# A change to a kernel

A Trainium2 kernel in raw Bass. Each change is traced through the code before it is run; then its result is given, and at the end why.

## The inputs

From the reference program:

~~~python
kernel_name = 'mk_adaln_d2_jaxref_r8_5ba522'
~~~

The reference program's inputs, by name, type and shape:

~~~text
L0_attn_x: float32 [2, 1024, 128]
L0_attn_w_qkv: float32 [384, 128]
L0_attn_b_qkv: float32 [384]
L0_attn_w_lepe: float32 [128, 1, 3]
L0_attn_b_lepe: float32 [128]
L0_ffn_wqkv: float32 [2, 128, 1536]
L0_ffn_q_scale: float32 [2, 64]
L0_ffn_k_scale: float32 [2, 64]
L0_ffn_wo: float32 [2, 512, 128]
L0_ffn_ln_g: float32 [2, 128]
L0_ffn_ln_b: float32 [2, 128]
L0_ffn_w1: float32 [2, 128, 682]
L0_ffn_b1: float32 [2, 682]
L0_ffn_w2: float32 [2, 341, 128]
L0_ffn_b2: float32 [2, 128]
L0_c: float32 [2, 128]
L0_wmod: float32 [128, 768]
L1_attn_Wq: float32 [128, 128]
L1_attn_bq: float32 [128]
L1_attn_Wk: float32 [128, 128]
L1_attn_bk: float32 [128]
L1_attn_Wv: float32 [128, 128]
L1_attn_bv: float32 [128]
L1_attn_gamma: float32 [128]
L1_attn_beta: float32 [128]
L1_ffn_Wg: float32 [4, 128, 4]
L1_ffn_bg: float32 [4, 4]
L1_ffn_W1: float32 [4, 128, 512]
L1_ffn_b1: float32 [4, 512]
L1_ffn_W2: float32 [4, 512, 128]
L1_ffn_b2: float32 [4, 128]
L1_c: float32 [2, 128]
L1_wmod: float32 [128, 768]
~~~

## The kernel

This version passes the check below. Parts that the changes do not touch are left out, as marked.

~~~python
from contextlib import ExitStack, contextmanager
import numpy as np
import concourse.bass as bass
import concourse.mybir as mybir
F32 = mybir.dt.float32
BF16 = mybir.dt.bfloat16
F32R = mybir.dt.float32r
ALU = mybir.AluOpType
ACT = mybir.ActivationFunctionType
AX = mybir.AxisListType
P = 128
BATCH, SEQ, DIM = 2, 1024, 128
TOK = BATCH * SEQ
CHUNK = 512
CHUNKS = TOK // CHUNK
TILES = TOK // P
SEQ_TILES = SEQ // P
# ... lines 18 to 34 left out
ROUNDS, EXPERTS, FF = 4, 4, 512
FF_TILES = FF // P
def high_part(dve, dst, src):
    return dve.tensor_copy(dst, src)
def low_part(dve, dst, src, high):
    return dve.tensor_tensor(dst, src, high.bitcast(F32), ALU.subtract)
# ... lines 41 to 86 left out
    before = nc.snapshot_sems()
# ... lines 88 to 94 left out
def prologue(nc, k, A):
# ... lines 96 to 100 left out
    with ctx:
# ... lines 102 to 116 left out
        def _(act):
            act.dma_start(k.x[:, :], A["x"]).then_inc(loaded, 16)
            act.wait_ge(c_in, 16)
            act.activation(e[:, :], k.c[:, :], ACT.Exp, scale=-1.0).then_inc(exps, 1)
# ... lines 121 to 151 left out
LN_SEMS = ("mean", "centred", "squared", "var", "rooted", "inverse", "spread", "scaled", "shifted")
def layer_norm(nc, k, tag, src, dst, scale, shift, residual=None, names=sems, aside=None):
    mean, centred, squared, var, rooted, inverse, spread, scaled, shifted = names(nc, *(f"{tag}_{n}" for n in LN_SEMS))
    ctx = ExitStack()
    with ctx:
# ... lines 157 to 193 left out
        def _(act):
            def square(c):
                act.wait_ge(centred, c + 1)
                act.activation(sq[:, at[c]], d[:, at[c]], ACT.Square).then_inc(squared, 1)
            def root(c):
                act.wait_ge(var, c + 1)
                act.activation(dev[:, tiles[c]], var_bank[c], ACT.Sqrt, bias=k.eps[:, 0:1]).then_inc(rooted, 1)
            def add_shift(c):
                act.wait_ge(scaled, c + 1)
                act.activation(dst[:, at[c]], d[:, at[c]], ACT.Identity, bias=shift(c * CHUNK // SEQ))\
                   .then_inc(shifted, 1)
            square(0)
            for c in range(CHUNKS):
                if c + 1 < CHUNKS:
                    square(c + 1)
                root(c)
                if c:
                    add_shift(c - 1)
            add_shift(CHUNKS - 1)
        @block.vector
        def _(dve):
            def centre(c):
                dve.wait_ge(mean, c + 1)
                dve.tensor_tensor(d[:, at[c]], src[:, at[c]], k.psum[:, c, :], ALU.subtract).then_inc(centred, 1)
# ... lines 218 to 220 left out
            def rescale(c):
                dve.wait_ge(spread, c + 1)
                dve.scalar_tensor_tensor(d[:, at[c]], d[:, at[c]], scale(c * CHUNK // SEQ), spread_bank[c],
                                         ALU.mult, ALU.mult).then_inc(scaled, 1)
# ... lines 225 to 233 left out
            if residual:
                x, gate = residual
                for c in range(CHUNKS):
                    dve.wait_ge(shifted, c + 1)
                    dve.scalar_tensor_tensor(x[:, at[c]], dst[:, at[c]], gate(c * CHUNK // SEQ), x[:, at[c]],
                                             ALU.mult, ALU.add)
class OperandRing:
    BLOCKS = (((0, 1, 4), (2, 3), (5,)), ((0, 2, 5), (1, 3), (4,)))
    def __init__(self, nc, k, tag, ctx):
# ... lines 243 to 245 left out
        self.part = [ctx.enter_context(nc.sbuf_tensor(f"{tag}_{n}", [P, 2, TOK], BF16)) for n in ("hi", "mid", "lo")]
# ... lines 247 to 273 left out
def project_heads(nc, k, tag, h, A, rotary, operands):
    (w_in, projected, drained, floored, exped, feature, swapped, swap_drained, cosined, sined, operand, hi_done,
# ... lines 276 to 281 left out
    with ctx:
# ... lines 283 to 354 left out
        def _(act):
# ... lines 356 to 358 left out
            def exp_low(s):
                act.wait_ge(floored, s + 1)
                act.activation(tmp[:, s, :], tmp[:, s, :], ACT.Exp).then_inc(exped, 1)
# ... lines 362 to 393 left out
        def _(dve):
# ... lines 395 to 409 left out
            def less_hi(s):
                dve.wait_ge(hi_done, s + 1)
                dve.tensor_tensor(val[:, s, :], val[:, s, :], of(part[0], s), ALU.subtract).then_inc(rest1, 1)
# ... lines 413 to 431 left out
        def _(pool):
            operands.clear(pool)
            def feature_sum(s):
                pool.wait_ge(exped, s + 1)
# ... lines 436 to 440 left out
            def lo(s):
                pool.wait_ge(mid_done, s + 1)
                pool.tensor_tensor(of(part[2], s), val[:, s, :], of(part[1], s), ALU.subtract).then_inc(lo_done, 1)
# ... lines 444 to 450 left out
def attention(nc, k, tag, scale, causal, operands, pool_aside=None):
# ... lines 452 to 460 left out
    STEPS = 2 * SEQ_TILES
# ... lines 462 to 466 left out
    with ctx:
# ... lines 468 to 512 left out
        def _(sp):
# ... lines 514 to 536 left out
            for it in range(UNITS):
# ... lines 538 to 540 left out
                if it + RING < UNITS:
                    sp.wait_ge(exp_done, GROUP * STEPS * (it + 1))
# ... lines 543 to 549 left out
        def _(pe):
# ... lines 551 to 554 left out
            def maximum(m, half):
                it, p, j, t = max_at(m)
                if half == 0:
                    buf = claim(("max", m))
                    if m % (2 * STEPS) == 0:
# ... lines 560 to 581 left out
            def score(g, i):
                it, half, t = g // STEPS, g // SEQ_TILES % 2, g % SEQ_TILES
# ... lines 584 to 590 left out
            def values(g):
                it, half, t = g // STEPS, g // SEQ_TILES % 2, g % SEQ_TILES
                r = it % RING
                pe.wait_ge(exp_done, GROUP * (g + 1))
                if g % STEPS == 0:
# ... lines 596 to 629 left out
            for g in range(LAST):
                it, half = g // STEPS, g // SEQ_TILES % 2
# ... lines 632 to 644 left out
        def _(act):
# ... lines 646 to 648 left out
            for g in range(LAST):
                for i, h in enumerate(heads_of(g)):
# ... lines 651 to 654 left out
                    act.activation(probs[:, g % PB, h, :], st_bank[e % 3], ACT.Exp, scale=scale).then_inc(exp_done, 1)
# ... lines 656 to 659 left out
        def _(dve):
            def maximum(m):
# ... lines 662 to 665 left out
                if (m + 1) % (2 * SEQ_TILES) == 0:
# ... lines 667 to 671 left out
                    dve.tensor_tensor(neg_parts[:, at, :, 1, :], neg[:, at, :, :], neg_parts[:, at, :, 0, :], ALU.subtract)\
# ... lines 673 to 700 left out
        def _(pool):
# ... lines 702 to 725 left out
            def mask(it, t):
                g = it * STEPS + (t if t < 4 else SEQ_TILES + t)
                pool.wait_ge(exp_done, GROUP * (g + 1))
                if it * SEQ_TILES + t >= 2:
                    back = it * SEQ_TILES + t - 2
                    bit, bt = back // SEQ_TILES, back % SEQ_TILES
                    pool.wait_ge(pv_done, bit * STEPS + (bt if bt < 4 else SEQ_TILES + bt) + 1)
# ... lines 733 to 737 left out
            if pool_aside is not None:
                pool_aside(pool)
            for it in range(UNITS):
                if it + 1 < UNITS:
                    if it:
                        pool.wait_ge(pv_done, it * STEPS)
# ... lines 744 to 843 left out
def shift_tokens(dve, s, done=None):
# ... lines 845 to 850 left out
    if done is not None:
        last.then_inc(done, 1)
LAYER_WEIGHTS = 3
def window_layer(nc, k, s, prologue, l):
# ... lines 855 to 858 left out
    with (rearmed(nc, *(f"{n}_{l}" for n in (
# ... lines 860 to 1030 left out
        def _(act):
# ... lines 1032 to 1038 left out
            def square(i, which, bank, ready, reduced, done):
                act.wait_ge(ready, i + 1)
                if i:
                    act.wait_ge(reduced, i)
                act.activation(sq[:, which, :], bank, ACT.Square).then_inc(done, 1)
            def root(c):
                act.wait_ge(q_reduced, 4 * c + 4)
                act.wait_ge(k_reduced, 4 * c + 4)
                at = stat[:, 4 * c:4 * c + 4, :, :]
                act.activation(at, at, ACT.Sqrt).then_inc(rooted, 1)
# ... lines 1049 to 1067 left out
            def exp(u):
# ... lines 1069 to 1071 left out
                for e in range(2):
                    for j in range(2):
                        act.activation(pr[:, u % 3, e, j, :], s_banks[:, e, j, :], ACT.Exp,
# ... lines 1075 to 1086 left out
            for n in range(SLOTS):
                if n % 4 == 0 and 4 <= n < TILES + 4:
                    root(n // 4 - 1)
# ... lines 1090 to 1094 left out
                if n < TILES:
                    square(n, 0, q_bank, q_ready, q_reduced, q_squared)
# ... lines 1097 to 1100 left out
                if n < TILES:
                    square(n, 1, k_bank, k_ready, k_reduced, k_squared)
# ... lines 1103 to 1253 left out
def geglu(nc, k, s, l, upcoming):
    NT = len(HID_TILES)
    with (rearmed(nc, *(f"ffn_{n}_{l}" for n in ("h_high", "h_split", "a", "g", "gelu", "gated", "out", "added"))) as
# ... lines 1257 to 1268 left out
        def _(pe):
# ... lines 1270 to 1273 left out
            def up(c):
                pe.wait_ge(split, c + 1)
                for i, m in enumerate(HID_TILES):
                    if c:
                        pe.wait_ge(gelu_done, NT * (c - 1) + i + 1)
                    up_product(c, i, m, HID).then_inc(g_ready, 1)
                for i, m in enumerate(HID_TILES):
                    if c:
                        pe.wait_ge(gated, NT * (c - 1) + i + 1)
                    up_product(c, i, m, 0).then_inc(a_ready, 1)
            def down(c):
                pe.wait_ge(gated, NT * (c + 1))
                if c >= 2:
                    pe.wait_ge(added, c - 1)
                for i, m in enumerate(HID_TILES):
                    last = pe.matmul(k.psum[:, 6 + c % 2, :], s.w2[0:m, i, :], hid[0:m, c % 2, i, :],
                                     start=i == 0, stop=i == NT - 1)
                last.then_inc(out_ready, 1)
            up(0)
            for c in range(CHUNKS):
                if c + 1 < CHUNKS:
                    up(c + 1)
                down(c)
# ... lines 1297 to 1341 left out
class ChunkNorm:
    def __init__(self, nc, k, tag, src, dst, room, banks, scale, shift):
# ... lines 1344 to 1348 left out
        (self.mean, self.centred, self.squared, self.var, self.rooted, self.inverse, self.spread, self.scaled,
         self.shifted) = sems(nc, *(f"{tag}_{n}" for n in LN_SEMS))
# ... lines 1351 to 1353 left out
    def centre(self, dve, c):
        dve.wait_ge(self.mean, c + 1)
        dve.tensor_tensor(self.d[:, self.at[c]], self.src[:, self.at[c]], self.bank[c], ALU.subtract)\
           .then_inc(self.centred, 1)
    def square(self, act, c):
        act.wait_ge(self.centred, c + 1)
        act.activation(self.sq[:, self.at[c]], self.d[:, self.at[c]], ACT.Square).then_inc(self.squared, 1)
# ... lines 1361 to 1367 left out
    def root(self, act, c):
        act.wait_ge(self.var, c + 1)
        act.activation(self.dev[:, self.tiles[c]], self.bank[c][:, 0:4], ACT.Sqrt, bias=self.k.eps[:, 0:1])\
           .then_inc(self.rooted, 1)
# ... lines 1372 to 1381 left out
    def rescale(self, dve, c):
        dve.wait_ge(self.spread, c + 1)
        dve.scalar_tensor_tensor(self.d[:, self.at[c]], self.d[:, self.at[c]], self.scale(c * CHUNK // SEQ),
                                 self.bank[c], ALU.mult, ALU.mult).then_inc(self.scaled, 1)
    def add_shift(self, act, c):
        act.wait_ge(self.scaled, c + 1)
        act.activation(self.dst[:, self.at[c]], self.d[:, self.at[c]], ACT.Identity,
                       bias=self.shift(c * CHUNK // SEQ)).then_inc(self.shifted, 1)
def heads_and_experts(nc, k, A, part, h, store):
    with ExitStack() as ctx:
# ... lines 1392 to 1395 left out
        centred_x, square = sb("centred_x", [P, TOK]), sb("square", [P, TOK])
# ... lines 1397 to 1407 left out
        hidden = sb("hidden", [P, 2, FF_TILES, CHUNK])
        hidden_high = sb("hidden_high", [P, 2, FF_TILES, CHUNK], F32R)
        hidden_low = sb("hidden_low", [P, 2, FF_TILES, CHUNK], F32R)
# ... lines 1411 to 1418 left out
        ex = sb("exp", [P, TILES, EXPERTS])
# ... lines 1420 to 1428 left out
        z = square[:, :].rearrange("p (t c) -> p t c", c=DIM)
        room = (centred_x, square, deviation, inverse)
        banks = [4, 5, 6, 7]
        n3 = ChunkNorm(nc, k, "ln3", h, h, room, banks, lambda b: norm[:, 0:1], lambda b: norm[:, 1:2])
        n4 = ChunkNorm(nc, k, "ln4", k.x, cur, room, banks, part(1, 4), part(1, 3))
        PER_ROUND = CHUNKS * EXPERTS
        STEPS = ROUNDS * PER_ROUND
        GATES = 2 * ROUNDS
        LOWS = FF_TILES - 1
# ... lines 1438 to 1440 left out
        weights_loaded, norm_loaded, small_loaded = sems(nc, "moe_w_loaded", "moe_norm_loaded", "moe_small_loaded")
        (cleared, compared, guarded, turned, h_added, x_added, first_high, first_split, w1_split, w2_split, w_split,
         logits, logits_read, shifted, exped, chain, weights_ready, weights_turned, rows_done, rows_stored, up_done, gelu_done,
         down_done, weighted, added, cur_high_done, cur_split, high_first, high_rest, low_done, low_last, finished,
         stored) = sems(
            nc, *(f"moe_{n}" for n in (
                "z_cleared", "z_compared", "z_guarded", "z_turned", "h_added", "x_added", "first_cur_high",
                "first_cur_split", "w1_high", "w2_high", "w_split", "logits", "logits_read", "shifted", "exp",
                "gate_chain", "weights", "weights_turned", "rows", "rows_stored", "up", "gelu", "down", "weighted",
                "added", "cur_high", "cur_split", "hidden_high_first", "hidden_high_rest", "hidden_low",
                "hidden_low_last", "finished", "stored")))
        def place(n):
            return n // PER_ROUND, n // EXPERTS % CHUNKS, n % EXPERTS
        def gate_after(n):
            g = n // 8 + 1
            return g if n % 8 == 1 and 1 <= g < GATES else None
        def tiles_of(g):
            return slice(HALF_TILES * (g % 2), HALF_TILES * (g % 2 + 1))
        def chunk_in(i, lag):
            return i - lag if 0 <= i - lag < CHUNKS else None
        PERIODS = CHUNKS + 4
        with nc.Block() as block:
            @block.sync
            def _(sp):
                z_rows = k.z.rearrange("b h (n q) d -> (b h n) (q d)", q=DIM // HEAD_DIM)
                z_rows = z_rows.rearrange("(t p) c -> p t c", p=P)
                for c in range(CHUNKS):
                    sp.dma_start(raw[:, tiles[c], :], z_rows[:, tiles[c], :]).then_inc(z_loaded[c], 16)
                sp.dma_start(norm[:, :], A["norm_cols"]).then_inc(norm_loaded, 16)
                sp.dma_start(w1[:, :, :], A["moe_w1"]).then_inc(weights_loaded, 16)
                sp.dma_start(w2[:, :, :, :], A["moe_w2"]).then_inc(weights_loaded, 16)
                sp.dma_start(b1[:, :, :], A["moe_b1"]).then_inc(small_loaded, 16)
                sp.dma_start(b2[:, :], A["moe_b2"]).then_inc(small_loaded, 16)
                sp.dma_start(wg[:, :, :], A["moe_wg"]).then_inc(small_loaded, 16)
                sp.dma_start(bg[:, :, :], A["moe_bg"]).then_inc(small_loaded, 16)
                for n in range(STEPS):
                    g, c, e = n // 8, n // EXPERTS % 2, n % EXPERTS
                    if n % 8 == 0:
                        sp.wait_ge(rows_done, g + 1)
                        sp.dma_start(k.gate_rows[g].rearrange("e (t i) -> t e i", i=P), rows[:, g % 2, :])\
                          .then_inc(rows_stored, 16)
                        sp.wait_ge(rows_stored, 16 * (g + 1))
                    if n >= SPREADS:
                        sp.wait_ge(weighted, n - SPREADS + 1)
                    at = slice(c * CHUNK, (c + 1) * CHUNK)
                    sp.dma_start(spread_w[:, n % SPREADS, :], k.gate_rows[g, e, at].partition_broadcast(P))\
                      .then_inc(spread_loaded[n % SPREADS], 16)
                for c in range(CHUNKS):
                    sp.wait_ge(finished, c + 1)
                    sp.dma_start(store[:, cols[c]], k.x[:, cols[c]]).then_inc(stored, 16)
                sp.wait_ge(stored, 16 * CHUNKS)
            @block.tensor
            def _(pe):
                def turn(c):
                    pe.wait_ge(guarded, c + 1)
                    for t in range(4):
                        last = pe.transpose(n3.bank[c][:, t * P:(t + 1) * P], z[:, 4 * c + t, :], k.ident[:, :])
                    last.then_inc(turned, 1)
                def up(n):
                    r, c, e = place(n)
                    if e == 0 and r == 0:
                        pe.wait_ge(first_split, c + 1)
                    if e == 0 and r > 0:
                        pe.wait_ge(cur_split, CHUNKS * (r - 1) + c + 1)
                    if n == 0:
                        pe.wait_ge(w_split, 1)
                    for f in range(FF_TILES):
                        if n:
                            pe.wait_ge(gelu_done, FF_TILES * (n - 1) + f + 1)
                        w = slice(f * P, (f + 1) * P)
                        matmul_split(pe, k.psum[:, f, :], w1_high[:, e, w], w1_low[:, e, w], cur_high[:, cols[c]],
                                     cur_low[:, cols[c]]).then_inc(up_done, 1)
                def down(n):
                    e = n % EXPERTS
# ... lines 1515 to 1521 stand in the diff
                        if f < LOWS:
                            pe.wait_ge(low_done, LOWS * n + f + 1)
                        else:
                            pe.wait_ge(low_last, n + 1)
                        last = matmul_split(pe, k.psum[:, OUT_BANKS[n % 3], :], w2_high[:, e, f, :],
                                            w2_low[:, e, f, :], hidden_high[:, n % 2, f, :], hidden_low[:, n % 2, f, :],
                                            start=f == 0, stop=f == FF_TILES - 1)
                    last.then_inc(down_done, 1)
                def gate_logits(g):
                    r, half = g // 2, g % 2
                    if r:
                        pe.wait_ge(added, PER_ROUND * (r - 1) + 8 * (half + 1))
                    else:
                        pe.wait_ge(n4.shifted, 2 * half + 2)
                    if g:
                        pe.wait_ge(rows_done, g)
                    else:
                        pe.wait_ge(small_loaded, 16 * 4)
                        pe.wait_ge(n4.scaled, 3)
                    for t in range(HALF_TILES * half, HALF_TILES * (half + 1)):
                        last = pe.matmul(k.psum[:, 6, t * EXPERTS:(t + 1) * EXPERTS], cur[:, t * P:(t + 1) * P],
                                         wg[:, r, :], start=True, stop=True)
                    last.then_inc(logits, 1)
                def turn_weights(g):
                    pe.wait_ge(weights_ready, g + 1)
                    pe.matmul(k.psum[0:W_ROWS, 6, 0:P], weight[:, tiles_of(g), :].rearrange("p t e -> p (t e)"),
                              k.ident[:, :], start=True, stop=True).then_inc(weights_turned, 1)
                for i in range(PERIODS):
                    c = chunk_in(i, 3)
                    if c is not None:
                        n4.variance(pe, c)
                    c = chunk_in(i, 1)
                    if c is not None:
                        n3.variance(pe, c)
                    c = chunk_in(i, 0)
                    if c is not None:
                        turn(c)
                    c = chunk_in(i, 3)
                    if c is not None:
                        n4.spread_inverse(pe, c)
                    c = chunk_in(i, 2)
                    if c is not None:
                        pe.wait_ge(x_added, c + 1)
                        n4.average(pe, c)
                    c = chunk_in(i, 1)
                    if c is not None:
                        n3.spread_inverse(pe, c)
                    c = chunk_in(i, 0)
                    if c is not None:
                        pe.wait_ge(h_added, c + 1)
# ... lines 1572 to 1585 stand in the diff
                    g = gate_after(n)
                    if g:
                        gate_logits(g)
            @block.scalar
            def _(act):
                def take_rows(g):
                    act.wait_ge(weights_turned, g + 1)
# ... lines 1593 to 1623 stand in the diff
                        act.wait_ge(low_last, n - 1)
                    for f in range(FF_TILES):
                        act.wait_ge(up_done, FF_TILES * n + f + 1)
                        act.activation(hidden[:, n % 2, f, :], k.psum[:, f, :], ACT.Gelu_apprx_tanh,
                                       bias=b1[:, e, f:f + 1]).then_inc(gelu_done, 1)
                    if n >= 2:
                        act.wait_ge(down_done, n - 1)
                    for f in range(1, FF_TILES):
# ... lines 1632 to 1643 stand in the diff
            def _(pool):
                def add_term(n):
                    at = cols[n // EXPERTS % CHUNKS]
                    pool.wait_ge(weighted, n + 1)
# ... lines 1648 to 1653 stand in the diff
                pool.wait_ge(w1_split, 1)
                low_part(pool, w1_low[:, :, :], w1[:, :, :], w1_high[:, :, :]).then_inc(w_split, 1)
                pool.tensor_copy(w2_high[:, :, :, :], w2[:, :, :, :]).then_inc(w2_split, 1)
                for c in range(CHUNKS):
                    pool.wait_ge(first_high, c + 1)
                    low_part(pool, cur_low[:, cols[c]], cur[:, cols[c]], cur_high[:, cols[c]]).then_inc(first_split, 1)
# ... lines 1660 to 1673 stand in the diff
                def link(ins):
                    count[0] += 1
                    ins.then_inc(chain, 1)
                    dve.wait_ge(chain, count[0])
                def compare(c):
                    dve.wait_ge(z_loaded[c], 16)
                    dve.tensor_tensor(same[:, tiles[c], :], raw[:, tiles[c], :], raw[:, tiles[c], :], ALU.is_equal)\
                       .then_inc(compared, 1)
                def guard(c):
                    dve.wait_ge(compared, c + 1)
                    dve.wait_ge(cleared, 1)
                    dve.copy_predicated(z[:, tiles[c], :], same[:, tiles[c], :].bitcast(mybir.dt.uint32),
                                        raw[:, tiles[c], :]).then_inc(guarded, 1)
                def add_head(c):
                    dve.wait_ge(turned, c + 1)
                    dve.tensor_tensor(h[:, cols[c]], h[:, cols[c]], n3.bank[c], ALU.add).then_inc(h_added, 1)
                def add_x(c):
                    dve.wait_ge(n3.shifted, c + 1)
                    dve.scalar_tensor_tensor(k.x[:, cols[c]], h[:, cols[c]], part(1, 2)(c * CHUNK // SEQ),
                                             k.x[:, cols[c]], ALU.mult, ALU.add).then_inc(x_added, 1)
                def first_cast(c):
                    dve.wait_ge(n4.shifted, c + 1)
                    high_part(dve, cur_high[:, cols[c]], cur[:, cols[c]]).then_inc(first_high, 1)
                def cast_first(i):
                    if i >= 2:
                        dve.wait_ge(down_done, i - 1)
                    dve.wait_ge(gelu_done, FF_TILES * i + 1)
                    high_part(dve, hidden_high[:, i % 2, 0, :], hidden[:, i % 2, 0, :]).then_inc(high_first, 1)
                def lower_hidden(i):
                    for f in range(LOWS):
                        if f == 0:
                            dve.wait_ge(high_first, i + 1)
                        else:
                            dve.wait_ge(high_rest, LOWS * i + f)
                        low_part(dve, hidden_low[:, i % 2, f, :], hidden[:, i % 2, f, :], hidden_high[:, i % 2, f, :])\
                            .then_inc(low_done, 1)
                def weigh(i):
                    dve.wait_ge(down_done, i + 1)
                    dve.wait_ge(spread_loaded[i % SPREADS], 16 * (i // SPREADS + 1))
                    if i >= 2:
                        dve.wait_ge(added, i - 1)
                    dve.scalar_tensor_tensor(term[:, i % 2, :], k.psum[:, OUT_BANKS[i % 3], :],
                                             b2[:, i % EXPERTS:i % EXPERTS + 1], spread_w[:, i % SPREADS, :],
                                             ALU.add, ALU.mult).then_inc(weighted, 1)
                def split_cur(q, done):
                    c = q % CHUNKS
                    dve.wait_ge(added, done)
                    high_part(dve, cur_high[:, cols[c]], cur[:, cols[c]]).then_inc(cur_high_done, 1)
                    dve.wait_ge(cur_high_done, q + 1)
                    low_part(dve, cur_low[:, cols[c]], cur[:, cols[c]], cur_high[:, cols[c]]).then_inc(cur_split, 1)
                def finish(c):
                    dve.wait_ge(added, STEPS - PER_ROUND + EXPERTS * (c + 1))
                    dve.scalar_tensor_tensor(k.x[:, cols[c]], cur[:, cols[c]], part(1, 5)(c * CHUNK // SEQ),
                                             k.x[:, cols[c]], ALU.mult, ALU.add).then_inc(finished, 1)
                def shift_logits(g):
                    r, these, n = g // 2, tiles_of(g), HALF_TILES
                    dve.wait_ge(logits, g + 1)
                    bias = bg[:, r, :].unsqueeze(1).broadcast_to([P, n, EXPERTS])
                    at = slice(these.start * EXPERTS, these.stop * EXPERTS)
                    dve.tensor_tensor(logit[:, these, :], k.psum[:, 6, at].rearrange("p (t e) -> p t e", e=EXPERTS),
                                      bias, ALU.add).then_inc(logits_read, 1)
                    dve.wait_ge(logits_read, g + 1)
                    link(dve.tensor_reduce(top[:, these], logit[:, these, :], AX.X, ALU.max))
                    dve.tensor_tensor(ex[:, these, :], logit[:, these, :],
                                      top[:, these].unsqueeze(2).broadcast_to([P, n, EXPERTS]), ALU.subtract)\
                       .then_inc(shifted, 1)
                    for e in range(EXPERTS):
                        dve.memset(rank[:, these, e:e + 1], float(EXPERTS - 1 - e)).then_inc(chain, 1)
                        count[0] += 1
                def rank_logits(g, d):
                    these, m = tiles_of(g), EXPERTS - d
                    link(dve.tensor_tensor(wins[:, these, 0:m], logit[:, these, 0:m], logit[:, these, d:EXPERTS], ALU.is_ge))
                    link(dve.tensor_tensor(rank[:, these, d:EXPERTS], rank[:, these, d:EXPERTS], wins[:, these, 0:m], ALU.add))
                    link(dve.tensor_tensor(rank[:, these, 0:m], rank[:, these, 0:m], wins[:, these, 0:m], ALU.subtract))
                def keep_two(g):
                    these = tiles_of(g)
                    link(dve.tensor_scalar(rank[:, these, :], rank[:, these, :], 2.0, None, ALU.is_lt))
                def normalise(g):
                    these = tiles_of(g)
                    dve.wait_ge(exped, g + 1)
                    link(dve.tensor_tensor(ex[:, these, :], ex[:, these, :], rank[:, these, :], ALU.mult))
                    link(dve.tensor_reduce(total[:, these], ex[:, these, :], AX.X, ALU.add))
                    link(dve.reciprocal(total[:, these], total[:, these]))
                    if g >= 2:
                        dve.wait_ge(weights_turned, g - 1)
                    dve.tensor_tensor(weight[:, these, :], ex[:, these, :],
                                      total[:, these].unsqueeze(2).broadcast_to([P, HALF_TILES, EXPERTS]), ALU.mult)\
                       .then_inc(weights_ready, 1)
                for i in range(PERIODS):
                    c = chunk_in(i, 4)
                    if c is not None:
                        n4.rescale(dve, c)
                    c = chunk_in(i, 3)
                    if c is not None:
                        n4.centre(dve, c)
                    c = chunk_in(i, 2)
                    if c is not None:
                        if c == 0:
                            dve.wait_ge(norm_loaded, 16)
                        n3.rescale(dve, c)
                    c = chunk_in(i, 1)
                    if c is not None:
                        n3.centre(dve, c)
                    c = chunk_in(i, 0)
                    if c is not None:
                        compare(c)
                        guard(c)
                    c = chunk_in(i, 4)
                    if c is not None:
                        first_cast(c)
                    c = chunk_in(i, 3)
                    if c is not None:
                        n4.invert(dve, c)
                    c = chunk_in(i, 2)
                    if c is not None:
                        add_x(c)
                    c = chunk_in(i, 1)
                    if c is not None:
                        n3.invert(dve, c)
# ... lines 1793 to 1806 stand in the diff
                        weigh(i - 1)
                    if i + 1 < STEPS:
                        lower_hidden(i + 1)
                    if i % EXPERTS == 2 and i > EXPERTS:
                        q = i // EXPERTS - 1
                        if q < CHUNKS * (ROUNDS - 1):
                            split_cur(q, EXPERTS * (q + 1))
                        else:
                            finish(q % CHUNKS)
                    g = gate_after(i - 1)
                    if g:
                        shift_logits(g)
                        rank_logits(g, 1)
                    g = gate_after(i - 2)
                    if g:
# ... lines 1822 to 1827 stand in the diff
    k = Core()
    k.A = A
    with ExitStack() as ctx:
        def sb(name, shape, dt=F32):
            return ctx.enter_context(nc.sbuf_tensor(name, shape, dt))
        k.x = sb("x_ch", [P, TOK])
        k.ident = sb("ident", [P, P])
        k.ident_bf = sb("ident_bf", [P, P], BF16)
        k.ones_mean = sb("ones_mean_sb", [P, P])
        k.c = sb("c_cols", [P, 2 * BATCH])
        k.eps = sb("eps", [P, 1])
        k.mod = sb("mod", [P, 2, 6, BATCH])
        k.psum = ctx.enter_context(nc.psum_tensor("psum", [P, 8, 512], F32))
        k.parts = nc.dram_tensor("qk_parts", (2, BATCH, GROUPS, 2, TERMS, HEAD_DIM, 2, SEQ), BF16).ap()
        k.z = nc.dram_tensor("z_heads", (BATCH, HEADS, SEQ, HEAD_DIM), F32).ap()
        k.gate_rows = nc.dram_tensor("gate_rows", (2 * ROUNDS, EXPERTS, TOK // 2), F32).ap()
        prologue(nc, k, A)
        m = k.mod
        def part(l, i):
            return lambda b: m[:, l, i, b:b + 1]
        with scope(nc), ExitStack() as a:
            k.v_ch = a.enter_context(nc.sbuf_tensor("v_ch0", [P, TOK], F32))
            k.v_tok = a.enter_context(nc.sbuf_tensor("v_tok0", [P, SEQ_TILES, UNITS, 32], F32))
            k.att = a.enter_context(nc.sbuf_tensor("att0", [P, SEQ_TILES, UNITS, 32], F32))
            lepe = Lepe(nc, k, A, a)
            with ExitStack() as ring:
                operands = OperandRing(nc, k, "att0", ring)
                with nc.sbuf_tensor("h0", [P, TOK], F32) as h:
                    layer_norm(nc, k, "ln0", k.x, h, part(0, 1), part(0, 0))
                    project_heads(nc, k, "rot", h, A, True, operands)
                attention(nc, k, "att0", 1.0 / float(np.sqrt(HEAD_DIM)), False, operands, lepe.convolve)
            residual_attention(nc, k, "res0", lepe)
        with scope(nc):
            windowed_layers(nc, k, A, part)
        with scope(nc), nc.sbuf_tensor("h1", [P, TOK], F32) as h:
            causal_block(nc, k, A, part, h)
            heads_and_experts(nc, k, A, part, h, out)
def lay_out(inputs):
    i = {n: np.asarray(a) for n, a in inputs.items()}
    f = np.ascontiguousarray
    A = dict(shape_constants())
    A["x"] = f(i["L0_attn_x"].reshape(TOK, DIM).T)
    A["c"] = f(np.concatenate([i["L0_c"], i["L1_c"]]).T)
    A["wmod0"], A["wmod1"] = i["L0_wmod"], i["L1_wmod"]
    def by_channel(t):
        qk = np.moveaxis(t[..., :2 * DIM].reshape(t.shape[:-1] + (2, GROUPS, 2, 2, HEAD_DIM)), -3, -1)
        return np.concatenate([qk.reshape(t.shape[:-1] + (2 * DIM,)), t[..., 2 * DIM:]], -1)
    A["rot_w"] = f(by_channel(i["L0_attn_w_qkv"].T))
    A["rot_b"] = f(by_channel(i["L0_attn_b_qkv"]).reshape(3, DIM).T)
    A["lepe"] = f(np.concatenate([i["L0_attn_w_lepe"][:, 0, :], i["L0_attn_b_lepe"][:, None]], 1))
    A["plain_w"] = f(by_channel(np.concatenate([i[f"L1_attn_W{n}"].T for n in "qkv"], 1)))
    A["plain_b"] = f(by_channel(np.concatenate([i[f"L1_attn_b{n}"] for n in "qkv"])).reshape(3, DIM).T)
    A["norm_cols"] = f(np.stack([i["L1_attn_gamma"], i["L1_attn_beta"]], 1))
    A["moe_w1"] = f(i["L1_ffn_W1"].transpose(1, 0, 2))
    A["moe_w2"] = f(i["L1_ffn_W2"].reshape(EXPERTS, FF_TILES, P, DIM).transpose(2, 0, 1, 3))
    A["moe_b1"] = f(i["L1_ffn_b1"].reshape(EXPERTS, FF_TILES, P).transpose(2, 0, 1))
    A["moe_b2"] = f(i["L1_ffn_b2"].T)
    A["moe_wg"] = f(i["L1_ffn_Wg"].transpose(1, 0, 2))
    A["moe_bg"] = f(np.broadcast_to(i["L1_ffn_bg"][None], (P, ROUNDS, EXPERTS)))
    rot = (np.arange(W_DIM) + W_DIM // 2) % W_DIM
    A["win_wqkv"] = f(i["L0_ffn_wqkv"].reshape(DEPTH, DIM, 3, INNER))
    scales = np.stack([i["L0_ffn_q_scale"], i["L0_ffn_q_scale"][:, rot],
                       i["L0_ffn_k_scale"], i["L0_ffn_k_scale"][:, rot]], 1)
# ... lines 1891 to 1913 left out
~~~

## The check

Each version is built for the chip and then run in the instruction-level simulator with its race detector on. The run must end, and the outputs must be finite and agree with the reference within bounds. A version can fail by a data race, a semaphore race, a deadlock, NaN or inf, wrong values, a read of memory that it has not written, or a refusal by the build. The simulator fills memory that was never written with NaN and refuses most reads of bytes that still belong to an earlier tile.

## Change 1, to the kernel above

~~~diff
--- before.py
+++ after.py
@@ -1515,7 +1515,7 @@
                     if n == 0:
                         pe.wait_ge(w_split, 2)
                     if n < 3:
-                        pe.wait_ge(n4.scaled, CHUNKS)
+                        pe.wait_ge(n4.scaled, (1, 2, 4)[n])
                     else:
                         pe.wait_ge(weighted, n - 2)
                     for f in range(FF_TILES):
@@ -1572,14 +1572,17 @@
                         n3.average(pe, c)
                     if i == 4:
                         up(0)
+                    if i == 5:
+                        up(1)
                     if i == 6:
+                        down(0)
                         gate_logits(0)
-                for n in range(STEPS):
+                for n in range(1, STEPS):
                     if n + 1 < STEPS:
                         up(n + 1)
-                    if n == 0:
+                    if n == 1:
                         turn_weights(0)
-                    g = gate_after(n - 3)
+                    g = gate_after(n - 5)
                     if g:
                         turn_weights(g)
                     down(n)
@@ -1593,31 +1596,7 @@
                     if g >= 2:
                         act.wait_ge(rows_stored, 16 * (g - 1))
                     act.activation(rows[:, g % 2, :], k.psum[0:W_ROWS, 6, 0:P], ACT.Copy).then_inc(rows_done, 1)
-                def gate_exp(g):
-                    act.wait_ge(shifted, g + 1)
-                    act.activation(ex[:, tiles_of(g), :], ex[:, tiles_of(g), :], ACT.Exp).then_inc(exped, 1)
-                for i in range(PERIODS):
-                    c = chunk_in(i, 4)
-                    if c is not None:
-                        n4.add_shift(act, c)
-                    c = chunk_in(i, 3)
-                    if c is not None:
-                        n4.square(act, c)
-                    c = chunk_in(i, 2)
-                    if c is not None:
-                        n3.add_shift(act, c)
-                    c = chunk_in(i, 1)
-                    if c is not None:
-                        n3.square(act, c)
-                    c = chunk_in(i, 3)
-                    if c is not None:
-                        n4.root(act, c)
-                    c = chunk_in(i, 1)
-                    if c is not None:
-                        n3.root(act, c)
-                gate_exp(0)
-                act.wait_ge(small_loaded, 16 * 4)
-                for n in range(STEPS):
+                def activate(n):
                     e = n % EXPERTS
                     if n >= 2:
                         act.wait_ge(low_done, LOWS * (n - 1))
@@ -1632,12 +1611,42 @@
                         act.wait_ge(gelu_done, FF_TILES * n + f + 1)
                         act.activation(hidden_high[:, n % 2, f, :], hidden[:, n % 2, f, :], ACT.Copy)\
                            .then_inc(high_rest, 1)
-                    if n == 0:
+                def gate_exp(g):
+                    act.wait_ge(shifted, g + 1)
+                    act.activation(ex[:, tiles_of(g), :], ex[:, tiles_of(g), :], ACT.Exp).then_inc(exped, 1)
+                for i in range(PERIODS):
+                    c = chunk_in(i, 4)
+                    if c is not None:
+                        n4.add_shift(act, c)
+                    c = chunk_in(i, 3)
+                    if c is not None:
+                        n4.square(act, c)
+                    c = chunk_in(i, 2)
+                    if c is not None:
+                        n3.add_shift(act, c)
+                    c = chunk_in(i, 1)
+                    if c is not None:
+                        n3.square(act, c)
+                    c = chunk_in(i, 3)
+                    if c is not None:
+                        n4.root(act, c)
+                    c = chunk_in(i, 1)
+                    if c is not None:
+                        n3.root(act, c)
+                    if i == 4:
+                        act.wait_ge(small_loaded, 16 * 4)
+                        activate(0)
+                    if i == 6:
+                        activate(1)
+                gate_exp(0)
+                for n in range(2, STEPS):
+                    activate(n)
+                    if n == 2:
                         take_rows(0)
-                    g = gate_after(n - 4)
+                    g = gate_after(n - 6)
                     if g:
                         take_rows(g)
-                    g = gate_after(n - 2)
+                    g = gate_after(n - 3)
                     if g:
                         gate_exp(g)
             @block.gpsimd
@@ -1648,6 +1657,11 @@
                     if n % EXPERTS:
                         pool.wait_ge(added, n)
                     pool.tensor_tensor(cur[:, at], cur[:, at], term[:, n % 2, :], ALU.add).then_inc(added, 1)
+                def lower_last(n):
+                    f = LOWS
+                    pool.wait_ge(high_rest, LOWS * (n + 1))
+                    pool.tensor_tensor(hidden_low[:, n % 2, f, :], hidden[:, n % 2, f, :],
+                                       hidden_high[:, n % 2, f, :].bitcast(F32), ALU.subtract).then_inc(low_last, 1)
                 pool.memset(square[:, :], 0.0).then_inc(cleared, 1)
                 pool.wait_ge(weights_loaded, 16 * 2)
                 pool.tensor_copy(w1_high[:, :, :], w1[:, :, :]).then_inc(w1_split, 1)
@@ -1660,14 +1674,12 @@
                     if c == 0:
                         pool.wait_ge(w2_split, 1)
                         low_part(pool, w2_low[:, :, :, :], w2[:, :, :, :], w2_high[:, :, :, :]).then_inc(w_split, 1)
-                for n in range(STEPS + 2):
+                    if c in (1, 2):
+                        lower_last(c - 1)
+                for n in range(2, STEPS + 2):
                     if n < STEPS:
-                        f = LOWS
-                        pool.wait_ge(high_rest, LOWS * (n + 1))
-                        pool.tensor_tensor(hidden_low[:, n % 2, f, :], hidden[:, n % 2, f, :],
-                                           hidden_high[:, n % 2, f, :].bitcast(F32), ALU.subtract).then_inc(low_last, 1)
-                    if n >= 2:
-                        add_term(n - 2)
+                        lower_last(n)
+                    add_term(n - 2)
             @block.vector
             def _(dve):
                 count = [0]
@@ -1793,14 +1805,18 @@
                     c = chunk_in(i, 0)
                     if c is not None:
                         add_head(c)
-                shift_logits(0)
-                for d in range(1, EXPERTS):
-                    rank_logits(0, d)
-                keep_two(0)
+                    if i == 5:
+                        cast_first(0)
+                        lower_hidden(0)
+                    if i == 6:
+                        shift_logits(0)
+                        for d in range(1, EXPERTS):
+                            rank_logits(0, d)
+                        keep_two(0)
+                        cast_first(1)
+                        lower_hidden(1)
                 normalise(0)
-                cast_first(0)
-                lower_hidden(0)
-                for i in range(STEPS + 1):
+                for i in range(1, STEPS + 1):
                     if i + 1 < STEPS:
                         cast_first(i + 1)
                     if i:
@@ -1822,6 +1838,8 @@
                         rank_logits(g, 2)
                         rank_logits(g, 3)
                         keep_two(g)
+                    g = gate_after(i - 3)
+                    if g:
                         normalise(g)
                 finish(CHUNKS - 1)
 def build(nc, A, out):
~~~

### Trace

1. Hunks in order.
   - PE `down`: the wait for n < 3 falls from `n4.scaled` >= 4 to (1, 2, 4)[n].
   - PE periods: `up(1)` enters at i=5 and `down(0)` at i=6 before `gate_logits(0)`. The main loop starts at n=1, `turn_weights(0)` sits at n=1, and later ones use `gate_after(n - 5)`.
   - ACT: the step body becomes `activate`, with `activate(0)` at i=4 and `activate(1)` at i=6. `take_rows(0)` sits at n=2, later rows at n-6, `gate_exp` at n-3.
   - Pool: `lower_last(0)` and `lower_last(1)` enter the first-split loop at c=1 and c=2; the main loop starts at 2.
   - DVE: `cast_first`/`lower_hidden` of 0 enter at i=5; the first gate's logits and those of 1 enter at i=6. `normalise(g)` moves to i-3.

2. PSUM in `down(0..2)`. ChunkNorm `banks = [4, 5, 6, 7]`, so `n4.scaled` = c+1 means `rescale(c)` has finished reading bank 4+c, its last norm use. Earlier readers of that bank (centre, root) precede it through mean, var, rooted, inverse and spread. The definition of `OUT_BANKS` is left out. Bank 6 carries logits and turned weights, and banks 0 to 3 carry `up`, so three output banks drawn from 4, 5, 7 remain; (1, 2, 4) fits the order 4, 5, 7. On the printed lines there is no conflict: `down(0)` in bank 4 can overlap only norm work on bank 7.

3. Can the queues lock at i=4? PE reaches `up(0)` after `n4.average(2)` and `n3.spread_inverse(3)`. These need `x_added` 3 and n3's inverse 4, supplied by DVE at i=4 from ACT's `n3.add_shift(2)` and `n3.root(3)`, both before `activate(0)`. `up(0)` needs `first_split` 1: DVE `first_cast(0)`, which waits for `n4.shifted` 1, ACT's first act at i=4. Pool then splits. `activate(0)` gets `up_done` 1..4, giving `gelu_done` 1..4 and `high_rest` 1..3. Nothing here waits on i=5.

4. i=5. ACT does `n4.add_shift(1)`, `n4.square(2)`, `n3.add_shift(3)`, `n4.root(2)`. PE does variance(2), spread_inverse(2), average(3), then `up(1)` with `gelu_done` 1..4 as its per-bank waits. DVE does rescale(1), centre(2), n3 rescale(3), `first_cast(1)`, invert(2), add_x(3), then `cast_first(0)` on `gelu_done` 1 and `lower_hidden(0)` on `high_first` 1, `high_rest` 1 and 2. Pool at c=1 needs `first_high` 2, then `high_rest` 3. All come from work already placed ahead.

5. i=6. PE runs variance(3) and spread_inverse(3) first; inverse 4 comes from DVE `n4.invert(3)`, which stands before `shift_logits(0)`. `down(0)` needs `w_split` 2 (Pool at c=0), `low_done` 1..3 and `low_last` 1, all from step 4. `gate_logits(0)` needs `n4.shifted` 2, `small_loaded` 64 and `n4.scaled` 3 (DVE rescale(2) at the start of i=6). Then `shift_logits(0)` passes. `cast_first(1)` needs `gelu_done` 5: ACT reaches `activate(1)` after add_shift(2), square(3), root(3), and `up_done` 5..8 came from i=5. Pool at c=2 needs `first_high` 3 and `high_rest` 6, both supplied.

6. i=7 and the exit. DVE rescale(3) has spread 4, ACT add_shift(3) follows, then `first_cast(3)`. ACT `gate_exp(0)` meets `shifted` 1, and `normalise(0)` meets `exped` 1. PE at n=1 issues `up(2)` on `gelu_done` 5..8, then `turn_weights(0)` on `weights_ready` 1. `activate(2)` wants `low_done` 3, `low_last` 1 and `down_done` 1, all met; `take_rows(0)` follows. `gate_logits(1)` at PE n=1 waits for `rows_done` 1, which needs `down(0)`, `gate_logits(0)`, `up(2)` and `turn_weights(0)`, all earlier on PE. No cycle.

7. Now `down(0)` precedes `gate_logits(0)`: could `add_term(0)` overwrite `cur` while logits read it? `add_term(0)` waits `weighted` 1; `weigh(0)` is on DVE at i=1, behind `shift_logits(0)`, which waited on `logits` 1. Ordered by semaphores rather than by PE position.

8. Double buffers. Gelu of step 2 rewrites `hidden` slot 0 after `low_done` 3 and `low_last` 1, so the DVE and Pool reads are finished. `hidden_high` and `hidden_low` slot 0 are rewritten after `down_done` 1 (ACT before its copies, DVE in `cast_first(2)`). Pool's `lower_last(2)` inherits that through `high_rest` 9, incremented by copies behind ACT's wait. Steps 0 and 1 write untouched slots. `b1` is covered because `act.wait_ge(small_loaded, 16 * 4)` moved before `activate(0)`.

9. Later gates, with k = 8(g-1)+1. Logits come at PE k, shift at DVE k+1, `gate_exp` after `activate(k+3)`, normalise at the end of DVE k+3, turn at PE k+5, rows after `activate(k+6)`, while spread 8g = k+7 is first weighed at DVE k+8. DVE k+3 opens with `cast_first(k+4)`, needing `activate(k+4)`, which stands behind `gate_exp(g)`; that needs only `shifted` from DVE k+1. PE k+5 turning needs DVE k+3, whose PE needs end at `up(k+4)` and `down(k+2)`. `activate(k+6)` needs `up(k+6)`, issued before the turn. For g=1 this is 1, 2, 4, 4, 6, 7, 9; for g=7, k=49, rows come at 55 and spread 56 at DVE 57. Just early enough in both.

10. Bank 6 and shared rows. Turning g follows the read of logits g through `weights_ready`; `gate_logits(g+1)` at PE k+8 waits `rows_done` g+1 from ACT k+6. `ex`, `rank` and `total` use halves by g, and normalise(g) ends long before g+2 starts. The `chain` count is still incremented only by DVE in program order.

11. Counts. `lower_last` runs 0, 1, then 2..63, so `low_last` reaches 64; `add_term` runs 0..63; `down` runs 0 then 1..63; `cast_first` and `lower_hidden` cover 0..63; `weigh` covers 0..63 over i=1..64. No operand changes engine or memory, and no storage grows.

12. No fault is met. The riskiest access is `down(0)` writing its output bank while n4 still works on later chunks; `pe.wait_ge(n4.scaled, (1, 2, 4)[n])` closes it provided the unseen `OUT_BANKS` begins 4, 5, 7. The forecast is a pass.

Verdict before the run: it passes the check (chance of passing: 86 in 100).

### Result

The version passed the check. It also gave the right result on a Trainium2 chip.

## Why change 1 passed

A near version deadlocked:

~~~text
DeadlockException: Deadlock detected!
simulate(): machine quiescent with 26 timeline(s) still parked — deadlock:
  core 0 I-17895: parked on SemWait { wait: SyncWait { sync_type: semaphore, id: 209, ant_name: Some("moe_rows"), wait_mode: sem_ge_imm, wait_value: Some(1), wait_reg: None }, receive_overhead_ns: 0 }
  core 0 I-18201: parked on SemWait { wait: SyncWait { sync_type: semaphore, id: 178, ant_name: Some("ln4_scaled"), wait_mode: sem_ge_imm, wait_value: Some(4), wait_reg: None }, receive_overhead_ns: 12 }
[cut]
~~~

From that version to this one:

~~~diff
--- before.py
+++ after.py
@@ -1516,5 +1516,5 @@
                         pe.wait_ge(w_split, 2)
                     if n < 3:
-                        pe.wait_ge(n4.scaled, CHUNKS)
+                        pe.wait_ge(n4.scaled, (1, 2, 4)[n])
                     else:
                         pe.wait_ge(weighted, n - 2)
@@ -1581,5 +1581,5 @@
                     if n + 1 < STEPS:
                         up(n + 1)
-                    if n == 2:
+                    if n == 1:
                         turn_weights(0)
                     g = gate_after(n - 5)
@@ -1658,4 +1658,9 @@
                         pool.wait_ge(added, n)
                     pool.tensor_tensor(cur[:, at], cur[:, at], term[:, n % 2, :], ALU.add).then_inc(added, 1)
+                def lower_last(n):
+                    f = LOWS
+                    pool.wait_ge(high_rest, LOWS * (n + 1))
+                    pool.tensor_tensor(hidden_low[:, n % 2, f, :], hidden[:, n % 2, f, :],
+                                       hidden_high[:, n % 2, f, :].bitcast(F32), ALU.subtract).then_inc(low_last, 1)
                 pool.memset(square[:, :], 0.0).then_inc(cleared, 1)
                 pool.wait_ge(weights_loaded, 16 * 2)
@@ -1670,12 +1675,10 @@
                         pool.wait_ge(w2_split, 1)
                         low_part(pool, w2_low[:, :, :, :], w2[:, :, :, :], w2_high[:, :, :, :]).then_inc(w_split, 1)
-                for n in range(STEPS + 2):
+                    if c in (1, 2):
+                        lower_last(c - 1)
+                for n in range(2, STEPS + 2):
                     if n < STEPS:
-                        f = LOWS
-                        pool.wait_ge(high_rest, LOWS * (n + 1))
-                        pool.tensor_tensor(hidden_low[:, n % 2, f, :], hidden[:, n % 2, f, :],
-                                           hidden_high[:, n % 2, f, :].bitcast(F32), ALU.subtract).then_inc(low_last, 1)
-                    if n >= 2:
-                        add_term(n - 2)
+                        lower_last(n)
+                    add_term(n - 2)
             @block.vector
             def _(dve):
~~~

The narrow place is `down(0)`, now inside the norm periods at i == 6. `pe.wait_ge(n4.scaled, (1, 2, 4)[n])` asks it for `n4.scaled` 1 only, and `rescale(0)` stands at DVE i = 4.

The near version asked for `CHUNKS`, 4. The fourth increment is `rescale(3)` at DVE i = 7, behind `shift_logits(0)`, which waits for `logits` 1. PE issues `gate_logits(0)` only after `down(0)`, so the cycle is closed. "ln4_scaled" at 4 fits that PE wait, though ACT's `n4.add_shift(3)` at i = 7 waits for the same count and is starved by the same cycle; "moe_rows" at 1 is likely SP's first `sp.wait_ge(rows_done, g + 1)`, starved behind it. The rule is in the code: each queue runs in order, so a wait must not need an increment placed behind its own successor's result.

The other differing lines remove two more cycles that the near run did not reach (not run). Pool ran `lower_last(0)` only after `first_high` 4, whose cast is also at DVE i = 7, while `down(0)` needs `low_last` 1; now `if c in (1, 2): lower_last(c - 1)`. And `turn_weights(0)` at n == 2 stood behind `gate_logits(1)` at n = 1, which waits for `rows_done` 1; now `if n == 1:`. The old kernel was safe with `CHUNKS` because `down(0)` followed all the periods.

The trace in hindsight. The forecast was right. Steps 4 to 6 decide it: they order `low_last` 1 and `rows_done` 1 without a cycle, at two of the three places where the near version differs. At the third, step 5 orders `n4.scaled` 3 for `gate_logits(0)` but does not list `down(0)`'s own wait for 1, which `rescale(0)` at DVE i = 4 meets. Step 12 names the riskiest access as a bank overlap closed by the scaled wait; the near run shows the same line's other side, a deadlock when the count is 4, which the trace did not single out. Steps 2 and 12 rest on the left-out `OUT_BANKS` beginning 4, 5, 7, a guess they mark. The pass and the chip result are consistent with it, but the tuple itself stays unprinted.

To carry over. When a consumer is moved ahead on an in-order queue, trace each of its waits to the increment and check that no earlier instruction on the producer's queue waits for something issued after the consumer. Check helper queues such as Pool, and later trips, the same way.
